# A change to a kernel

A Trainium2 kernel in Tile for eight cores. Each change is traced through the code before it is run; then its result is given, and at the end why.

## The inputs

From the reference program:

~~~python
kernel_name = 'mk_xattn_ffn_d1_seqx_r4_6e8ebe'
~~~

The reference program's inputs, by name, type and shape, before any split over the cores:

~~~text
x: bfloat16 [32, 128, 256]
ctx_1024: bfloat16 [32, 128, 256]
L0_xattn_Wq: bfloat16 [256, 256]
L0_xattn_Wk: bfloat16 [256, 256]
L0_xattn_Wv: bfloat16 [256, 256]
L0_xattn_Wo: bfloat16 [256, 256]
L0_ffn_gate_w: bfloat16 [256, 8]
L0_ffn_w1: bfloat16 [8, 256, 1024]
L0_ffn_w2: bfloat16 [8, 1024, 256]
~~~

## The kernel

This version passes the check below.

~~~python
import concourse.bass as bass
from concourse import mybir
from concourse.replica_groups import get_cc_xor_peer_info
BF = mybir.dt.bfloat16
F32 = mybir.dt.float32
I32 = mybir.dt.int32
I16 = mybir.dt.int16
ET = mybir.EngineType
U32 = mybir.dt.uint32
ACT = mybir.ActivationFunctionType
ALU = mybir.AluOpType
AX = mybir.AxisListType
def input_shard_spec():
    return {
        "x": (("core_a", "core_b", "hbm"), None, None),
        "ctx_1024": (("core_a", "core_b", "hbm"), None, None),
    }
def kernel(tc, ins, outs):
    nc = tc.nc
    x, ctx = ins["x"], ins["ctx_1024"]
    out = outs[0]
    NB = 4
    ND = 15
    NP = 12
    with (
        tc.sbuf_pool(name="big", bufs=1) as big,
        tc.sbuf_pool(name="wk", bufs=3) as wk,
        tc.psum_pool(name="ps", bufs=1) as pp,
    ):
        att_cm = tc.sbuf_pool(name="att", bufs=1)
        att = att_cm.__enter__()
        awk_cm = tc.sbuf_pool(name="awk", bufs=3)
        awk = awk_cm.__enter__()
        def ps(tag, bufs, shape, dt=F32):
            return pp.tile(shape, dt, name=tag, tag=tag, bufs=bufs)
        x_sb = att.tile([128, NB, 256], BF, name="x_sb")
        xv = x.rearrange("b p c -> p b c")
        for i in range(2):
            nc.sync.dma_start(out=x_sb[:, 2 * i:2 * i + 2], in_=xv[:, 2 * i:2 * i + 2])
        c_sb = att.tile([128, NB, 256], BF, name="c_sb")
        nc.scalar.dma_start(out=c_sb[:], in_=ctx.rearrange("b p c -> p b c"))
        wsb = {}
        for i, n in enumerate(("Wk", "Wq", "Wv", "Wo")):
            wsb[n] = att.tile([128, 2, 256], BF, name="sb" + n)
            eng = nc.scalar if i % 2 == 0 else nc.sync
            eng.dma_start(out=wsb[n][:], in_=ins["L0_xattn_" + n].rearrange("(m p) i -> p m i", p=128))
        gw = big.tile([128, 2, 8], BF, name="gw")
        nc.sync.dma_start(out=gw[:], in_=ins["L0_ffn_gate_w"].rearrange("(k p) e -> p k e", p=128))
        w1 = big.tile([128, 8, 2, 1024], BF, name="w1")
        w2 = big.tile([128, 8, 8, 256], BF, name="w2")
        for e in range(8):
            nc.sync.dma_start(out=w1[:, e], in_=ins["L0_ffn_w1"][e].rearrange("(k p) f -> p k f", p=128))
            nc.sync.dma_start(out=w2[:, e], in_=ins["L0_ffn_w2"][e].rearrange("(k p) c -> p k c", p=128))
        ident = big.tile([128, 128], BF, name="ident")
        nc.gpsimd.memset(ident[:], 0.0)
        nc.gpsimd.affine_select(out=ident[:], in_=ident[:], pattern=[[-1, 128]], compare_op=ALU.not_equal,
                                fill=1.0, base=0, channel_multiplier=1)
        pidx = big.tile([128, 1], I32, name="pidx")
        nc.gpsimd.iota(pidx[:], pattern=[[0, 1]], base=0, channel_multiplier=1)
        ones = big.tile([128, 128], BF, name="ones")
        nc.vector.memset(ones[:], 1.0)
        warm = ps("av", 2, [128, 512])
        for i in range(27):
            nc.tensor.matmul(warm[:, 0:128], lhsT=ones[:], rhs=ones[:], start=True, stop=True)
        mhalf = big.tile([128, 2], F32, name="mhalf")
        nc.vector.memset(mhalf[:], -0.5)
        dume = big.tile([128, 1], F32, name="dume")
        nc.scalar.activation(dume[:], mhalf[:, 0:1], ACT.Exp)
        mpad = att.tile([128, NB, 4, 32], BF, name="mpad")
        nc.vector.memset(mpad[:].rearrange("p b r k -> p (b r k)").bitcast(F32), 0.0)
        podd = big.tile([128, 2], I32, name="podd")
        nc.vector.tensor_scalar(podd[:, 0:1], pidx[:], 4, 1, op0=ALU.logical_shift_right, op1=ALU.bitwise_and)
        nc.vector.tensor_scalar(podd[:, 1:2], pidx[:], 31, None, op0=ALU.bitwise_and)
        pmask = big.tile([128, 3], F32, name="pmask")
        nc.vector.tensor_copy(pmask[:, 1:3], podd[:])
        nc.vector.tensor_scalar(pmask[:, 0:1], podd[:, 0:1], -1.0, 1.0, op0=ALU.mult, op1=ALU.add)
        wcol = big.tile([128, 2], F32, name="wcol")
        nc.vector.memset(wcol[:, 0:1], 1.0)
        nc.vector.memset(wcol[0:64, 1:2], 3.0)
        nc.vector.memset(wcol[64:128, 1:2], 4.0)
        def ln_tiles(nm):
            return (big.tile([128, NB, 6], F32, name="st" + nm), big.tile([128, NB, 2], F32, name="mv" + nm),
                    big.tile([128, NB], F32, name="rs" + nm))
        vcopy = nc.vector.tensor_copy
        scopy = nc.scalar.copy
        wT = {n: att.tile([128, 2, 256], BF, name="T" + n) for n in ("Wk", "Wq", "Wv", "Wo")}
        cT = att.tile([128, 2, 512], BF, name="cT")
        def transpose_w(n, eng, tag):
            t = ps(tag, 1, [128, 2, 2, 128], BF)
            for k in range(2):
                for m in range(2):
                    nc.tensor.transpose(t[:, k, m], wsb[n][:, m, k * 128:(k + 1) * 128], ident[:])
            eng(wT[n][:], t[:].rearrange("p k m t -> p k (m t)"))
        xn = att.tile([128, NB, 256], BF, name="xn")
        xT = att.tile([128, 2, 512], BF, name="xT")
        st1, mv1, rs1 = ln_tiles("1")
        for i in range(2):
            bb = slice(2 * i, 2 * i + 2)
            for b in range(2 * i, 2 * i + 2):
                nc.vector.bn_stats(st1[:, b], x_sb[:, b])
                nc.vector.bn_aggr(mv1[:, b], st1[:, b])
            nc.vector.tensor_scalar(rs1[:, bb], mv1[:, bb, 1], 1e-5, None, op0=ALU.add)
            nc.gpsimd.tensor_tensor(rs1[:, bb], rs1[:, bb], mhalf[:], op=ALU.pow)
            for b in range(2 * i, 2 * i + 2):
                nc.vector.tensor_scalar(xn[:, b], x_sb[:, b], mv1[:, b, 0:1], rs1[:, b:b + 1], op0=ALU.subtract, op1=ALU.mult)
        vaug = att.tile([128, NB, 16, 34], BF, name="vaug")
        nc.gpsimd.memset(vaug[:].rearrange("p b h d -> p (b h d)").bitcast(F32), 0.0)
        nc.gpsimd.memset(vaug[0:64, :, :, 16:17], 1.0)
        nc.gpsimd.memset(vaug[64:128, :, :, 33:34], 1.0)
        selr = att.tile([128, 4, 2, 64], BF, name="selr")
        nc.gpsimd.iota(selr[:], pattern=[[2, 4], [1, 2], [0, 64]], base=0, channel_multiplier=0, allow_small_or_imprecise_dtypes=True)
        iota8 = big.tile([128, 8], F32, name="iota8")
        nc.gpsimd.iota(iota8[:], pattern=[[1, 8]], base=0, channel_multiplier=0, allow_small_or_imprecise_dtypes=True)
        umat = big.tile([128, 128], BF, name="umat")
        nc.gpsimd.memset(umat[:], 1.0)
        nc.gpsimd.affine_select(out=umat[:], in_=umat[:], pattern=[[1, 128]], compare_op=ALU.is_gt,
                                fill=0.0, base=0, channel_multiplier=-1)
        iota64 = big.tile([128, 64], BF, name="iota64")
        nc.gpsimd.iota(iota64[:], pattern=[[1, 64]], base=1, channel_multiplier=0, allow_small_or_imprecise_dtypes=True)
        iotad = big.tile([128, ND * 64], I16, name="iotad")
        nc.gpsimd.iota(iotad[:], pattern=[[2, ND * 64]], base=1024, channel_multiplier=0)
        iotat = big.tile([128, 512], I16, name="iotat")
        nc.gpsimd.iota(iotat[:], pattern=[[1, 512]], base=0, channel_multiplier=0)
        thr = big.tile([128, 8], F32, name="thr")
        nc.gpsimd.iota(thr[:], pattern=[[64, 8]], base=64, channel_multiplier=0, allow_small_or_imprecise_dtypes=True)
        e64 = big.tile([128, 8], F32, name="e64")
        nc.gpsimd.iota(e64[:], pattern=[[64, 8]], base=0, channel_multiplier=0, allow_small_or_imprecise_dtypes=True)
        cD = big.tile([128, 8], F32, name="cD")
        nc.gpsimd.iota(cD[:], pattern=[[-64, 8]], base=448, channel_multiplier=0, allow_small_or_imprecise_dtypes=True)
        tri8 = big.tile([128, 8, 8], F32, name="tri8")
        nc.gpsimd.memset(tri8[:], 1.0)
        nc.gpsimd.affine_select(out=tri8[:], in_=tri8[:], pattern=[[1, 8], [-1, 8]], compare_op=ALU.is_ge,
                                fill=0.0, base=0, channel_multiplier=0)
        iotab = big.tile([128, 16], F32, name="iotab")
        nc.gpsimd.iota(iotab[:], pattern=[[1, 16]], base=0, channel_multiplier=0, allow_small_or_imprecise_dtypes=True)
        meta = big.tile([128, NB, 10], BF, name="meta")
        nc.gpsimd.iota(meta[:, :, 0:1], pattern=[[0, NB], [0, 1]], base=0, channel_multiplier=1, allow_small_or_imprecise_dtypes=True)
        nc.gpsimd.iota(meta[:, :, 1:2], pattern=[[128, NB], [0, 1]], base=0, channel_multiplier=0, allow_small_or_imprecise_dtypes=True)
        Eslot = big.tile([128, NP], F32, name="Eslot")
        nc.gpsimd.iota(Eslot[0:64, 0:4], pattern=[[2, 4]], base=0, channel_multiplier=0, allow_small_or_imprecise_dtypes=True)
        nc.gpsimd.iota(Eslot[64:128, 0:4], pattern=[[2, 4]], base=1, channel_multiplier=0, allow_small_or_imprecise_dtypes=True)
        every = big.tile([128, NB, 8, 256], BF, name="every")
        sel = att.tile([128, 4, 128], BF, name="sel")
        nc.vector.tensor_scalar(sel[:], selr[:].rearrange("p g k s -> p g (k s)"), pmask[:, 2:3], -1.0, op0=ALU.is_equal, op1=ALU.mult)
        for k in range(2):
            t = ps("sa", 2, [128, 4, 128], BF)
            for b in range(NB):
                nc.tensor.transpose(t[:, b], c_sb[:, b, k * 128:(k + 1) * 128], ident[:])
            (scopy, vcopy)[k](cT[:, k], t[:].rearrange("p b t -> p (b t)"))
        transpose_w("Wk", scopy, "tr")
        transpose_w("Wq", vcopy, "mm")
        kT = att.tile([128, 2, 2, 512], BF, name="kT")
        qT = att.tile([128, 2, 512], BF, name="qT")
        for m in range(2):
            t = ps("sc", 2, [128, 512])
            for k in range(2):
                nc.tensor.matmul(t[:], lhsT=wT["Wk"][:, k, m * 128:(m + 1) * 128], rhs=cT[:, k], start=k == 0, stop=k == 1)
            for par in range(2):
                if m and par:
                    nc.vector.tensor_scalar(kT[:, m, par], t[:], pmask[:, par:par + 1], None, op0=ALU.mult)
                else:
                    nc.scalar.activation(kT[:, m, par], t[:], ACT.Copy, scale=pmask[:, par:par + 1])
        tx = [ps("av", 2, [128, 1024], BF) for k in range(2)]
        for i in range(2):
            for k in range(2):
                for b in range(2 * i, 2 * i + 2):
                    nc.tensor.transpose(tx[k][:, b * 128:(b + 1) * 128], xn[:, b, k * 128:(k + 1) * 128], ident[:])
        for k in range(2):
            vcopy(xT[:, k], tx[k][:, 0:512])
        for m in range(2):
            t = ps("sa", 2, [128, 512])
            for k in range(2):
                nc.tensor.matmul(t[:], lhsT=wT["Wq"][:, k, m * 128:(m + 1) * 128], rhs=xT[:, k], start=k == 0, stop=k == 1)
            nc.vector.tensor_scalar(qT[:, m], t[:], 0.25, None, op0=ALU.mult)
        transpose_w("Wv", scopy, "tr")
        gm = ps("mm", 1, [128, 8])
        for k in range(2):
            nc.tensor.matmul(gm[:], lhsT=ones[:], rhs=gw[:, k], start=k == 0, stop=k == 1)
        gwc = big.tile([128, 2, 8], BF, name="gwc")
        for k in range(2):
            nc.vector.scalar_tensor_tensor(gwc[:, k], gm[:], -1.0 / 256, gw[:, k], op0=ALU.mult, op1=ALU.add)
        mT = att.tile([128, NB, 128], BF, name="mT")
        ao = att.tile([128, NB, 256], BF, name="ao")
        aoT = att.tile([128, 2, 512], BF, name="aoT")
        x1 = big.tile([128, NB, 256], F32, name="x1")
        nm2 = big.tile([128, NB], F32, name="nm2")
        st2, mv2, rs2 = ln_tiles("2")
        hn = big.tile([128, NB, 256], BF, name="hn")
        x1b = big.tile([128, NB, 256], BF, name="x1b")
        hT = big.tile([128, 2, 512], BF, name="hT")
        pTs = {}
        def bsl(b):
            return slice(b * 128, (b + 1) * 128)
        def rsl(rt):
            return slice(32 * rt, 32 * rt + 32)
        def keep_warm(t, n):
            for _ in range(n):
                nc.tensor.matmul(t, lhsT=ones[:], rhs=ones[:], start=True, stop=True)
        def gen_a(b, rt):
            t = ps("sa", 2, [128, 2, 2, 128])
            for m in range(2):
                nc.tensor.matmul(t[:, m], lhsT=qT[rsl(rt), m, bsl(b)], rhs=kT[rsl(rt), m, :, bsl(b)], start=True, stop=True, tile_position=(32 * rt, 0))
                yield
            nc.vector.tensor_reduce(mpad[:, b, rt, 0:8], t[:].rearrange("p m r (k s) -> p (m r k) s", s=64), axis=AX.X, op=ALU.max)
        def gen_b(b, rt):
            t = ps("sa" if b == NB - 1 and rt >= 2 else "sc", 2, [128, 4, 128])
            for g in range(4):
                m, par = divmod(g, 2)
                nc.tensor.matmul(t[:, g], lhsT=kT[rsl(rt), m, par, bsl(b)], rhs=qT[rsl(rt), m, bsl(b)], start=True, stop=False, tile_position=(32 * rt, 0))
                yield
                nc.tensor.matmul(t[:, g], lhsT=sel[rsl(rt), g], rhs=mT[rsl(rt), b], start=False, stop=True, tile_position=(32 * rt, 0))
                yield
            nc.scalar.activation(pTs[b][:, rt], t[:], ACT.Exp)
        def weave(gens):
            gens = list(gens)
            while gens:
                for g in list(gens):
                    try:
                        next(g)
                    except StopIteration:
                        gens.remove(g)
        def stage_t(b):
            tm = ps("tr", 1, [128, 128], BF)
            nc.tensor.transpose(tm[:], mpad[:, b].rearrange("p r k -> p (r k)"), ident[:])
            nc.vector.tensor_copy(mT[:, b], tm[:])
        def stage_v(b):
            t = ps("mm", 1, [128, 512])
            for k in range(2):
                nc.tensor.matmul(t[:, 0:256], lhsT=cT[:, k, bsl(b)], rhs=wT["Wv"][:, k], start=k == 0, stop=k == 1)
            tv = t[:, 0:256].rearrange("p (h d) -> p h d", d=16)
            nc.scalar.activation(vaug[0:64, b, :, 0:16], tv[0:64], ACT.Copy)
            nc.scalar.activation(vaug[64:128, b, :, 17:33], tv[64:128], ACT.Copy)
        def stage_av(b, n=0):
            ts = []
            for rp in range(2):
                t = ps("av", 2, [128, 8, 2, 17])
                ts.append(t)
                if rp == 0:
                    keep_warm(t[:].rearrange("p j k d -> p (j k d)")[:, 0:128], n)
                for j in range(8):
                    m, r2, par = j // 4, (j // 2) % 2, j % 2
                    rt = rp * 2 + r2
                    h = m * 8 + rt * 2 + par
                    nc.tensor.matmul(t[:, j].rearrange("p k d -> p (k d)"), lhsT=pTs[b][:, rt, m * 2 + par], rhs=vaug[:, b, h], start=True, stop=True)
            recs = []
            for rp in range(2):
                rec = awk.tile([128, 8, 2], F32, name="rec")
                recs.append(rec)
                nc.vector.reciprocal(rec[:], ts[rp][:, :, :, 16])
            for rp in range(2):
                nc.vector.tensor_tensor(recs[rp][:], recs[rp][:], wcol[:].unsqueeze(1).broadcast_to([128, 8, 2]), op=ALU.mult)
            for rp in range(2):
                tmp = awk.tile([128, 8, 2, 16], F32, name="tmp")
                nc.vector.tensor_tensor(tmp[:], ts[rp][:, :, :, 0:16], recs[rp][:].unsqueeze(3).broadcast_to([128, 8, 2, 16]), op=ALU.mult)
                eng = nc.vector if b == NB - 1 and rp else nc.gpsimd
                aov = ao[:, b].rearrange("p (m rp x d) -> p m rp x d", m=2, rp=2, d=16)[:, :, rp]
                tq = tmp[:].rearrange("p (m x) k d -> p m x k d", m=2)
                eng.tensor_tensor(aov, tq[:, :, :, 0], tq[:, :, :, 1], op=ALU.add)
        def stage_ot(b):
            t = ps("tr", 1, [128, 2, 128], BF)
            for k in range(2):
                nc.tensor.transpose(t[:, k], ao[:, b, k * 128:(k + 1) * 128], ident[:])
            nc.scalar.copy(aoT[:, :, bsl(b)], t[:])
        def stage_ow(b):
            t = ps("mm", 1, [128, 512])
            nc.tensor.matmul(t[:, 0:256], lhsT=ident[:], rhs=x_sb[:, b], start=True, stop=False)
            for k in range(2):
                nc.tensor.matmul(t[:, 0:256], lhsT=aoT[:, k, bsl(b)], rhs=wT["Wo"][:, k], start=False, stop=k == 1)
            nc.scalar.copy(x1b[:, b], t[:, 0:256])
            nc.vector.bn_stats(st2[:, b], t[:, 0:256])
            nc.scalar.copy(x1[:, b], t[:, 0:256])
            nc.vector.bn_aggr(mv2[:, b], st2[:, b])
            nc.vector.tensor_scalar(rs2[:, b:b + 1], mv2[:, b, 1:2], 1e-5, None, op0=ALU.add)
            nc.gpsimd.tensor_tensor(rs2[:, b:b + 1], rs2[:, b:b + 1], mhalf[:, 0:1], op=ALU.pow)
        def stage_n(b):
            nc.vector.scalar_tensor_tensor(nm2[:, b:b + 1], mv2[:, b, 0:1], -1.0, rs2[:, b:b + 1], op0=ALU.mult, op1=ALU.mult)
            nc.scalar.activation(hn[:, b], x1[:, b], ACT.Identity, bias=nm2[:, b:b + 1], scale=rs2[:, b:b + 1])
        def stage_h(b, n):
            t = ps("sa", 2, [128, 2, 128], BF) if b else ps("tr", 1, [128, 2, 128], BF)
            keep_warm(t[:].rearrange("p k t -> p (k t)").bitcast(F32), n)
            for k in range(2):
                nc.tensor.transpose(t[:, k], x1b[:, b, k * 128:(k + 1) * 128], ident[:])
            nc.scalar.copy(hT[:, :, bsl(b)], t[:])
        mx = big.tile([128, NB, 8], F32, name="mx")
        mi = big.tile([128, NB, 8], U32, name="mi")
        mf = big.tile([128, NB, 2], F32, name="mf")
        m12 = big.tile([128, NB, 2, 8], F32, name="m12")
        msum = big.tile([128, NB, 8], BF, name="msum")
        wsd = big.tile([128, NB, 2, 8], F32, name="wsd")
        rnk = big.tile([128, NB, 8], F32, name="rnk")
        rm = big.tile([128, NB, 8], BF, name="rm")
        P = big.tile([128, NB, 8 * 64 + ND * 64], BF, name="P")
        def stage_rl(bs, w):
            t = ps("sa", 2, [128, 16, 8])
            keep_warm(t[:].rearrange("p k t -> p (k t)"), w)
            for i, b in enumerate(bs):
                for k in range(2):
                    nc.tensor.matmul(t[:, i], lhsT=hT[:, k, bsl(b)], rhs=gwc[:, k], start=k == 0, stop=k == 1)
            for i, b in enumerate(bs):
                nc.vector.max(mx[:, b], t[:, i])
            for i, b in enumerate(bs):
                nc.vector.max_index(mi[:, b], mx[:, b], t[:, i])
            bb = slice(bs[0], bs[-1] + 1)
            nc.vector.tensor_copy(mf[:, bb], mi[:, bb, 0:2])
            n = len(bs)
            nc.vector.tensor_tensor(m12[:, bb], iota8[:].unsqueeze(1).unsqueeze(1).broadcast_to([128, n, 2, 8]),
                                    mf[:, bb].unsqueeze(3).broadcast_to([128, n, 2, 8]), op=ALU.is_equal)
            nc.vector.tensor_tensor(msum[:, bb], m12[:, bb, 0], m12[:, bb, 1], op=ALU.add)
        def stage_rr(bs, w):
            rt = ps("sa", 2, [128, 16, 8])
            keep_warm(rt[:].rearrange("p k t -> p (k t)"), w)
            r = rt[:, 0:len(bs)]
            for i, b in enumerate(bs):
                for j in range(b):
                    nc.tensor.matmul(r[:, i], lhsT=ones[:], rhs=msum[:, j], start=j == 0, stop=False)
                nc.tensor.matmul(r[:, i], lhsT=umat[:], rhs=msum[:, b], start=b == 0, stop=True)
            bb = slice(bs[0], bs[-1] + 1)
            nc.vector.scalar_tensor_tensor(rm[:, bb], r, 1.0, msum[:, bb], op0=ALU.add, op1=ALU.mult)
            return r
        def stage_rc(bs, r):
            bb = slice(bs[0], bs[-1] + 1)
            nc.vector.tensor_copy(rnk[:, bb], r)
            nc.gpsimd.tensor_tensor(wsd[:, bb, 0], m12[:, bb, 0], m12[:, bb, 1], op=ALU.add)
            nc.gpsimd.tensor_tensor(wsd[:, bb, 1], m12[:, bb, 0], m12[:, bb, 1], op=ALU.subtract)
        def stage_p(b, lo, hi):
            nc.vector.tensor_tensor(P[:, b, lo * 64:hi * 64].rearrange("p (e s) -> p e s", s=64), iota64[:].unsqueeze(1).broadcast_to([128, hi - lo, 64]),
                                    rm[:, b, lo:hi].unsqueeze(2).broadcast_to([128, hi - lo, 64]), op=ALU.is_equal)
        for b in range(NB):
            pTs[b] = awk.tile([128, 4, 4, 128], BF, name="pT", tag="pT")
        def half_a(b, h):
            return [gen_a(b, 2 * h), gen_a(b, 2 * h + 1)] if b < NB else []
        def half_b(b, h):
            return [gen_b(b, 2 * h), gen_b(b, 2 * h + 1)]
        weave(half_a(0, 0))
        weave(half_a(0, 1))
        stage_v(0)
        stage_t(0)
        weave(half_a(1, 0))
        weave(half_b(0, 0) + half_a(1, 1))
        stage_v(1)
        stage_t(1)
        weave(half_b(0, 1) + half_a(2, 0))
        weave(half_b(1, 0) + half_a(2, 1))
        stage_v(2)
        stage_t(2)
        weave(half_b(1, 1) + half_a(3, 0))
        weave(half_b(2, 0) + half_a(3, 1))
        stage_av(0)
        stage_v(3)
        stage_t(3)
        weave(half_b(2, 1))
        stage_av(1)
        transpose_w("Wo", scopy, "tr")
        weave(half_b(3, 0))
        stage_ot(0)
        stage_av(2)
        stage_ow(0)
        weave(half_b(3, 1))
        def pe_ot(b, n):
            t = ps("tr", 1, [128, 2, 128], BF)
            keep_warm(t[:].rearrange("p k t -> p (k t)").bitcast(F32), n)
            for k in range(2):
                nc.tensor.transpose(t[:, k], ao[:, b, k * 128:(k + 1) * 128], ident[:])
            nc.scalar.copy(aoT[:, :, bsl(b)], t[:])
        def pe_ow(b, t, n):
            keep_warm(t[:, 0:128], n)
            nc.tensor.matmul(t, lhsT=ident[:], rhs=x_sb[:, b], start=True, stop=False)
            for k in range(2):
                nc.tensor.matmul(t, lhsT=aoT[:, k, bsl(b)], rhs=wT["Wo"][:, k], start=False, stop=k == 1)
            nc.scalar.copy(x1b[:, b], t)
        def bn(b, t):
            nc.vector.bn_stats(st2[:, b], t)
            nc.vector.bn_aggr(mv2[:, b], st2[:, b])
            nc.vector.tensor_scalar(rs2[:, b:b + 1], mv2[:, b, 1:2], 1e-5, None, op0=ALU.add)
            nc.gpsimd.tensor_tensor(rs2[:, b:b + 1], rs2[:, b:b + 1], mhalf[:, 0:1], op=ALU.pow)
        def nmr(b):
            nc.vector.scalar_tensor_tensor(nm2[:, b:b + 1], mv2[:, b, 0:1], -1.0, rs2[:, b:b + 1], op0=ALU.mult, op1=ALU.mult)
        def hnorm(b):
            nc.scalar.activation(hn[:, b], x1[:, b], ACT.Identity, bias=nm2[:, b:b + 1], scale=rs2[:, b:b + 1])
        def gather_static(b):
            for c in range(2):
                nc.tensor.matmul(gt[c][:], lhsT=hn[:, b, c * 128:(c + 1) * 128], rhs=P[:, b, 0:512], start=b == 0, stop=b == NB - 1)
        with tc.manual_schedule(engines={ET.PE, ET.DVE, ET.Activation, ET.Pool}):
            pe_ot(1, 0)
            stage_h(0, 0)
            stage_av(3, 0)
            t1 = ps("mm", 1, [128, 512])[:, 0:256]
            pe_ow(1, t1, 0)
            pe_ot(2, 0)
            stage_h(1, 0)
            stage_rl([0, 1], 0)
            nc.scalar.copy(x1[:, 1], t1)
            pe_ot(3, 0)
            t2 = ps("av", 2, [128, 256])
            t3 = ps("av", 2, [128, 256])
            pe_ow(2, t2[:], 0)
            pe_ow(3, t3[:], 0)
            bn(1, t1)
            bn(2, t2[:])
            r01 = stage_rr([0, 1], 0)
            stage_h(2, 0)
            stage_h(3, 0)
            nmr(0)
            hnorm(0)
            nc.scalar.copy(x1[:, 2], t2[:])
            nc.scalar.copy(x1[:, 3], t3[:])
            stage_p(0, 0, 8)
            nmr(1)
            hnorm(1)
            stage_rl([2, 3], 0)
            gt = [ps("sc", 2, [128, 512]) for c in range(2)]
            keep_warm(gt[0][:, 0:128], 0)
            gather_static(0)
            stage_p(1, 0, 8)
            r23 = stage_rr([2, 3], 3)
            bn(3, t3[:])
            nmr(2)
            hnorm(2)
            stage_p(2, 0, 8)
            nmr(3)
            hnorm(3)
            stage_p(3, 0, 8)
            idle = [ps("sa", 2, [128, 128]) for _ in range(2)]
            keep_warm(idle[0][:], 2)
            gather_static(1)
            keep_warm(idle[0][:], 4)
            gather_static(2)
            keep_warm(idle[0][:], 2)
            gather_static(3)
            keep_warm(idle[1][:], 4)
            nc.scalar.activation(dume[:], x1[:, 3, 0:1], ACT.Gelu)
        stage_rc([0, 1], r01)
        stage_rc([2, 3], r23)
        awk_cm.__exit__(None, None, None)
        att_cm.__exit__(None, None, None)
        ffn_cm = tc.sbuf_pool(name="ffn", bufs=1)
        ffn = ffn_cm.__enter__()
        fwk_cm = tc.sbuf_pool(name="fwk", bufs=3)
        fwk = fwk_cm.__enter__()
        xg = ffn.tile([128, 2, 8 * 64 + ND * 64], BF, name="xg")
        def gather(lo, hi, engs):
            for c in range(2):
                t = ps("sc", 2, [128, 512])
                for b in range(NB):
                    nc.tensor.matmul(t[:, 0:hi - lo], lhsT=hn[:, b, c * 128:(c + 1) * 128], rhs=P[:, b, lo:hi], start=b == 0, stop=b == NB - 1)
                engs[c](xg[:, c, lo:hi], t[:, 0:hi - lo])
        for lo in (0, 256):
            vcopy(xg[:, 0, lo:lo + 256], gt[0][:, lo:lo + 256])
            scopy(xg[:, 1, lo:lo + 256], gt[1][:, lo:lo + 256])
        nt = ps("mm", 1, [128, 8])
        for b in range(NB):
            nc.tensor.matmul(nt[:], lhsT=ones[:], rhs=msum[:, b], start=b == 0, stop=b == NB - 1)
        cmp = fwk.tile([128, 8, 8], F32, name="cmp")
        nc.vector.tensor_tensor(cmp[:], nt[:].unsqueeze(2).broadcast_to([128, 8, 8]), thr[:].unsqueeze(1).broadcast_to([128, 8, 8]), op=ALU.is_gt)
        ex = fwk.tile([128, 8], F32, name="ex")
        nc.vector.tensor_reduce(ex[:], cmp[:], axis=AX.X, op=ALU.add)
        nc.vector.tensor_tensor(cmp[:], tri8[:], ex[:].unsqueeze(1).broadcast_to([128, 8, 8]), op=ALU.mult)
        incl = fwk.tile([128, 8], F32, name="incl")
        nc.vector.tensor_reduce(incl[:], cmp[:], axis=AX.X, op=ALU.add)
        dd = fwk.tile([128, 8], F32, name="dd")
        nc.vector.tensor_tensor(dd[:], incl[:], ex[:], op=ALU.subtract)
        nc.vector.scalar_tensor_tensor(dd[:], dd[:], 64.0, cD[:], op0=ALU.mult, op1=ALU.add)
        cmb = fwk.tile([128, 16, 8], F32, name="cmb")
        nc.vector.tensor_tensor(cmb[:], incl[:].unsqueeze(1).broadcast_to([128, 16, 8]), iotab[:].unsqueeze(2).broadcast_to([128, 16, 8]), op=ALU.is_le)
        Eb = big.tile([128, 16], F32, name="Eb")
        nc.vector.tensor_reduce(Eb[:], cmb[:], axis=AX.X, op=ALU.add)
        nc.vector.tensor_scalar(Eb[:], Eb[:], 7.0, None, op0=ALU.min)
        Ei = big.tile([1, 16], I32, name="Ei")
        nc.vector.tensor_copy(Ei[:], Eb[0:1])
        wd2 = {}
        for i in range(ND):
            v = nc.values_load(Ei[0:1, i:i + 1], engines=[ET.SP], min_val=0, max_val=7, skip_runtime_bounds_check_because="block experts are clamped to 0..7")
            wd2[i] = fwk.tile([128, 8, 256], BF, name="wd2", tag="wd2", bufs=6)
            nc.sync.dma_start(out=wd2[i][:], in_=w2[:, bass.ds(v, 1)].rearrange("p a k f -> p (a k) f"))
        gg = fwk.tile([128, NB, 8], F32, name="gg")
        nc.vector.scalar_tensor_tensor(gg[:], rnk[:], 64.0, dd[:].unsqueeze(1).broadcast_to([128, NB, 8]), op0=ALU.is_ge, op1=ALU.mult)
        nc.vector.tensor_tensor(rnk[:], rnk[:], e64[:].unsqueeze(1).broadcast_to([128, NB, 8]), op=ALU.add)
        nc.vector.tensor_tensor(gg[:], gg[:], rnk[:], op=ALU.add)
        nc.vector.tensor_tensor(wsd[:], wsd[:], gg[:].unsqueeze(2).broadcast_to([128, NB, 2, 8]), op=ALU.mult)
        cd = fwk.tile([128, NB, 2], F32, name="cd")
        nc.vector.tensor_reduce(cd[:], wsd[:], axis=AX.X, op=ALU.add)
        ncs = fwk.tile([128, NB, 2], F32, name="ncs")
        nc.vector.tensor_scalar(ncs[:], cd[:], -1.0, None, op0=ALU.mult)
        dab = fwk.tile([128, NB], F32, name="dab")
        nc.vector.tensor_tensor(dab[:], ncs[:, :, 1], cd[:, :, 1], op=ALU.max)
        def dynamic_p(lo, hi, bs):
            for b in bs:
                av = fwk.tile([128, 512], I16, name="av", bufs=4)
                nc.scalar.activation(av[:, 0:hi - lo], iotad[:, lo:hi], ACT.Abs, bias=ncs[:, b, 0:1])
                nc.vector.tensor_scalar(P[:, b, 512 + lo:512 + hi], av[:, 0:hi - lo], dab[:, b:b + 1], None, op0=ALU.is_equal)
        dl = fwk.tile([128, NB], F32, name="dl")
        nc.vector.tensor_tensor(dl[:], mx[:, :, 0], mx[:, :, 1], op=ALU.subtract)
        nc.vector.tensor_tensor(dl[:], dl[:], rs2[:], op=ALU.mult)
        ed = fwk.tile([128, NB], F32, name="ed")
        nc.scalar.activation(ed[:], dl[:], ACT.Tanh, scale=0.5)
        wt = fwk.tile([128, 2, NB], F32, name="wt")
        nc.vector.tensor_scalar(wt[:, 0], ed[:], 0.5, 0.5, op0=ALU.mult, op1=ALU.add)
        nc.vector.tensor_scalar(wt[:, 1], ed[:], -0.5, 0.5, op0=ALU.mult, op1=ALU.add)
        c1 = fwk.tile([128, NB, 8], F32, name="c1")
        c2 = fwk.tile([128, NB, 8], F32, name="c2")
        nc.gpsimd.tensor_tensor(c1[:], m12[:, :, 0], wt[:, 0].unsqueeze(2).broadcast_to([128, NB, 8]), op=ALU.mult)
        nc.gpsimd.tensor_tensor(c2[:], m12[:, :, 1], wt[:, 1].unsqueeze(2).broadcast_to([128, NB, 8]), op=ALU.mult)
        nc.gpsimd.tensor_tensor(meta[:, :, 2:10], c1[:], c2[:], op=ALU.add)
        nc.gpsimd.memset(Eslot[64:128, 11:12], 0.0)
        nc.gpsimd.tensor_copy(Eslot[0:64, 4:12], Eb[0:64, 0:16:2])
        nc.gpsimd.tensor_copy(Eslot[64:128, 4:11], Eb[64:128, 1:15:2])
        eoh = fwk.tile([128, NP, 8], F32, name="eoh")
        nc.vector.tensor_tensor(eoh[:], iota8[:].unsqueeze(1).broadcast_to([128, NP, 8]), Eslot[:].unsqueeze(2).broadcast_to([128, NP, 8]), op=ALU.is_equal)
        g = {}
        y = ffn.tile([128, NP, 256], BF, name="y")
        PT = ffn.tile([128, NP, 512], BF, name="PT")
        nc.gpsimd.memset(y[64:128, NP - 1], 0.0)
        nc.gpsimd.memset(PT[64:128, NP - 1], 0.0)
        def layer1(blk, w1e, tag):
            j, h = divmod(blk, 2)
            if h == 0:
                g[j] = fwk.tile([128, 2, 8, 64], BF, name="g", tag="g", bufs=5)
            t = ps(tag, 2, [128, 8, 64])
            for f in range(8):
                for k in range(2):
                    nc.tensor.matmul(t[:, f], lhsT=w1e[:, k, f * 128:(f + 1) * 128], rhs=xg[:, k, blk * 64:(blk + 1) * 64], start=k == 0, stop=k == 1)
            nc.scalar.activation(g[j][:, h], t[:], ACT.Gelu)
        def layer2(j, w2s):
            t = ps(("mm", "tr")[j % 2], 1, [128, 256])
            for f in range(8):
                for h, w2e in enumerate(w2s):
                    nc.tensor.matmul(t[64 * h:64 * h + 64], lhsT=g[j][:, h, f], rhs=w2e[:, f], start=f == 0, stop=f == 7, tile_position=(0, 64 * h))
            n = 64 * len(w2s)
            nc.scalar.copy(y[0:n, j], t[0:n])
        acc = []
        def combine(j, b):
            nc.tensor.matmul(acc[b][:], lhsT=PT[:, j, bsl(b)], rhs=y[:, j], start=j == 0, stop=j == 3)
        layer1(0, w1[:, 0], "sa")
        layer1(1, w1[:, 1], "sa")
        layer1(2, w1[:, 2], "sa")
        dynamic_p(0, 512, (0,))
        layer2(0, [w2[:, 0], w2[:, 1]])
        dynamic_p(0, 512, (1,))
        layer1(3, w1[:, 3], "sa")
        dynamic_p(0, 512, (2,))
        layer1(4, w1[:, 4], "sa")
        dynamic_p(0, 512, (3,))
        layer2(1, [w2[:, 2], w2[:, 3]])
        layer1(5, w1[:, 5], "sa")
        gather(512, 1024, (vcopy, scopy))
        layer1(6, w1[:, 6], "sa")
        layer2(2, [w2[:, 4], w2[:, 5]])
        layer1(7, w1[:, 7], "sa")
        dynamic_p(512, ND * 64, range(NB))
        gather(1024, 1472, (vcopy, scopy))
        mt = ps("mm", 1, [128, NP, 10])
        for j in range(NP):
            n = 128 if j < NP - 1 else 64
            for b in range(NB):
                nc.tensor.matmul(mt[0:n, j], lhsT=P[:, b, j * 128:j * 128 + n], rhs=meta[:, b], start=b == 0, stop=b == NB - 1)
        tok = fwk.tile([128, NP], F32, name="tok")
        mtc = fwk.tile([128, NP, 10], F32, name="mtc")
        nc.vector.memset(mtc[64:128, NP - 1], 0.0)
        nc.vector.tensor_copy(mtc[:, 0:NP - 1], mt[:, 0:NP - 1])
        nc.vector.tensor_copy(mtc[0:64, NP - 1], mt[0:64, NP - 1])
        nc.vector.tensor_tensor(tok[:], mtc[:, :, 0], mtc[:, :, 1], op=ALU.add)
        nc.vector.tensor_tensor(eoh[:], eoh[:], mtc[:, :, 2:10], op=ALU.mult)
        ws = fwk.tile([128, NP], F32, name="ws")
        nc.vector.tensor_reduce(ws[:], eoh[:], axis=AX.X, op=ALU.add)
        def make_pt(j):
            n = 128 if j < NP - 1 else 64
            nc.vector.tensor_scalar(PT[0:n, j], iotat[0:n], tok[0:n, j:j + 1], ws[0:n, j:j + 1], op0=ALU.is_equal, op1=ALU.mult)
        wd = {}
        def fetch(i):
            v = nc.values_load(Ei[0:1, i:i + 1], engines=[ET.DVE], min_val=0, max_val=7, skip_runtime_bounds_check_because="block experts are clamped to 0..7")
            wd[i] = fwk.tile([128, 2, 1024], BF, name="wd1", tag="wd1", bufs=4)
            nc.vector.tensor_copy(wd[i][:].rearrange("p k f -> p (k f)"), w1[:, bass.ds(v, 1)].rearrange("p a k f -> p (a k f)"))
        fetch(0)
        fetch(1)
        layer1(8, wd[0], "sa")
        fetch(2)
        layer1(9, wd[1], "sa")
        fetch(3)
        acc.extend(ps(("av", "sc")[b // 2], 2, [128, 256]) for b in range(NB))
        with tc.manual_schedule(engines={ET.PE}):
            for j in range(4, NP):
                if j + 1 < NP:
                    fb = 2 * (j + 1) - 8
                    layer1(fb + 8, wd[fb], "sa")
                    if fb + 2 < ND:
                        fetch(fb + 2)
                layer2(j, [wd2[i] for i in (2 * j - 8, 2 * j - 7) if i < ND])
                if j + 1 < NP and fb + 1 < ND:
                    layer1(fb + 9, wd[fb + 1], "sa")
                    if fb + 3 < ND:
                        fetch(fb + 3)
                for i in range(2 * (j - 4), min(2 * (j - 4) + 2, NP)):
                    make_pt(i)
                if j == 5:
                    for i in range(3):
                        combine(i, 0)
                if j > 5:
                    combine(j - 2, 0)
            layer2(3, [w2[:, 6], w2[:, 7]])
            combine(NP - 2, 0)
            combine(NP - 1, 0)
            for j in range(3):
                combine(j, 1)
            combine(3, 0)
            for j in (*range(4, NP), 3):
                combine(j, 1)
            for b in (2, 3):
                for j in (0, 1, 2, *range(4, NP), 3):
                    combine(j, b)
        fo = big.tile([128, NB, 256], BF, name="fo")
        for b in range(NB):
            nc.vector.tensor_tensor(fo[:, b], x1[:, b], acc[b][:], op=ALU.add)
        ov = out.rearrange("(r b) p c -> b p r c", r=8)
        with tc.collective(replica_groups=[list(range(8))], shared_outs=[every[:]], sems=NB) as cc:
            for arm in tc.SwitchCoreId([ET.Pool, ET.SP, ET.Activation], n=128):
                r = arm.logical % 8
                if r:
                    peer = get_cc_xor_peer_info(arm.logical, r)
                    for b in range(NB):
                        cc.remote_dma(every[:, b, r], fo[:, b], remote_sem=cc.sems[b], pid=peer.peer_pid,
                                      routing_id=peer.peer_routing_id, dma_engine_mask=peer.peer_dma_mask)
                else:
                    cc.wait_entry_barrier(synchronizes=[every[:]])
                    inc = sum(bin(get_cc_xor_peer_info(arm.logical ^ q, q).peer_dma_mask).count("1") for q in range(1, 8))
                    for b in range(NB):
                        nc.scalar.copy(every[:, b, 0], fo[:, b])
                        cc.wait_inc(cc.sems[b], inc, acquire=[every[:, b]])
                        nc.sync.dma_start(out=ov[b], in_=every[:, b])
        fwk_cm.__exit__(None, None, None)
        ffn_cm.__exit__(None, None, None)
~~~

## The check

Each version is built for the chip and then run in the instruction-level simulator with its race detector on. The run must end, and the outputs must be finite and agree with the reference within bounds. A version can fail by a data race, a semaphore race, a deadlock, NaN or inf, wrong values, a read of memory that it has not written, or a refusal by the build. The simulator fills memory that was never written with NaN and refuses most reads of bytes that still belong to an earlier tile. Tile gives a tile its slot at its first write; tiles of one tag take their slots in the order in which the code first writes them, while other ready work may be reordered; a deadlock over slots is found when the kernel is built.

## Change 1, to the kernel above

~~~diff
--- before.py
+++ after.py
@@ -115,8 +115,8 @@
         nc.gpsimd.memset(umat[:], 1.0)
         nc.gpsimd.affine_select(out=umat[:], in_=umat[:], pattern=[[1, 128]], compare_op=ALU.is_gt,
                                 fill=0.0, base=0, channel_multiplier=-1)
-        iota64 = big.tile([128, 64], BF, name="iota64")
-        nc.gpsimd.iota(iota64[:], pattern=[[1, 64]], base=1, channel_multiplier=0, allow_small_or_imprecise_dtypes=True)
+        iota64 = big.tile([128, 64, 8], BF, name="iota64")
+        nc.gpsimd.iota(iota64[:], pattern=[[1, 64], [0, 8]], base=1, channel_multiplier=0, allow_small_or_imprecise_dtypes=True)
         iotad = big.tile([128, ND * 64], I16, name="iotad")
         nc.gpsimd.iota(iotad[:], pattern=[[2, ND * 64]], base=1024, channel_multiplier=0)
         iotat = big.tile([128, 512], I16, name="iotat")
@@ -322,9 +322,9 @@
             nc.vector.tensor_copy(rnk[:, bb], r)
             nc.gpsimd.tensor_tensor(wsd[:, bb, 0], m12[:, bb, 0], m12[:, bb, 1], op=ALU.add)
             nc.gpsimd.tensor_tensor(wsd[:, bb, 1], m12[:, bb, 0], m12[:, bb, 1], op=ALU.subtract)
-        def stage_p(b, lo, hi):
-            nc.vector.tensor_tensor(P[:, b, lo * 64:hi * 64].rearrange("p (e s) -> p e s", s=64), iota64[:].unsqueeze(1).broadcast_to([128, hi - lo, 64]),
-                                    rm[:, b, lo:hi].unsqueeze(2).broadcast_to([128, hi - lo, 64]), op=ALU.is_equal)
+        def stage_p(b):
+            nc.vector.tensor_tensor(P[:, b, 0:512].rearrange("p (s e) -> p s e", e=8), iota64[:],
+                                    rm[:, b].unsqueeze(1).broadcast_to([128, 64, 8]), op=ALU.is_equal)
         for b in range(NB):
             pTs[b] = awk.tile([128, 4, 4, 128], BF, name="pT", tag="pT")
         def half_a(b, h):
@@ -375,8 +375,8 @@
             nc.gpsimd.tensor_tensor(rs2[:, b:b + 1], rs2[:, b:b + 1], mhalf[:, 0:1], op=ALU.pow)
         def nmr(b):
             nc.vector.scalar_tensor_tensor(nm2[:, b:b + 1], mv2[:, b, 0:1], -1.0, rs2[:, b:b + 1], op0=ALU.mult, op1=ALU.mult)
-        def hnorm(b):
-            nc.scalar.activation(hn[:, b], x1[:, b], ACT.Identity, bias=nm2[:, b:b + 1], scale=rs2[:, b:b + 1])
+        def hnorm(b, src):
+            nc.scalar.activation(hn[:, b], src, ACT.Identity, bias=nm2[:, b:b + 1], scale=rs2[:, b:b + 1])
         def gather_static(b):
             for c in range(2):
                 nc.tensor.matmul(gt[c][:], lhsT=hn[:, b, c * 128:(c + 1) * 128], rhs=P[:, b, 0:512], start=b == 0, stop=b == NB - 1)
@@ -400,34 +400,31 @@
             r01 = stage_rr([0, 1], 0)
             stage_h(2, 0)
             stage_h(3, 0)
+            bn(3, t3[:])
             nmr(0)
-            hnorm(0)
+            hnorm(0, x1[:, 0])
+            stage_rl([2, 3], 0)
+            nmr(1)
+            hnorm(1, x1[:, 1])
+            stage_p(0)
+            nmr(2)
+            hnorm(2, t2[:])
+            r23 = stage_rr([2, 3], 0)
+            nmr(3)
+            hnorm(3, t3[:])
+            gt = [ps("sc", 2, [128, 512]) for c in range(2)]
+            gather_static(0)
+            stage_p(1)
+            gather_static(1)
+            stage_p(2)
+            stage_p(3)
+            idle = [ps("sa", 2, [128, 128]) for _ in range(2)]
+            keep_warm(idle[0][:], 4)
+            gather_static(2)
+            gather_static(3)
+            keep_warm(idle[1][:], 4)
             nc.scalar.copy(x1[:, 2], t2[:])
             nc.scalar.copy(x1[:, 3], t3[:])
-            stage_p(0, 0, 8)
-            nmr(1)
-            hnorm(1)
-            stage_rl([2, 3], 0)
-            gt = [ps("sc", 2, [128, 512]) for c in range(2)]
-            keep_warm(gt[0][:, 0:128], 0)
-            gather_static(0)
-            stage_p(1, 0, 8)
-            r23 = stage_rr([2, 3], 3)
-            bn(3, t3[:])
-            nmr(2)
-            hnorm(2)
-            stage_p(2, 0, 8)
-            nmr(3)
-            hnorm(3)
-            stage_p(3, 0, 8)
-            idle = [ps("sa", 2, [128, 128]) for _ in range(2)]
-            keep_warm(idle[0][:], 2)
-            gather_static(1)
-            keep_warm(idle[0][:], 4)
-            gather_static(2)
-            keep_warm(idle[0][:], 2)
-            gather_static(3)
-            keep_warm(idle[1][:], 4)
             nc.scalar.activation(dume[:], x1[:, 3, 0:1], ACT.Gelu)
         stage_rc([0, 1], r01)
         stage_rc([2, 3], r23)
@@ -444,9 +441,10 @@
                 for b in range(NB):
                     nc.tensor.matmul(t[:, 0:hi - lo], lhsT=hn[:, b, c * 128:(c + 1) * 128], rhs=P[:, b, lo:hi], start=b == 0, stop=b == NB - 1)
                 engs[c](xg[:, c, lo:hi], t[:, 0:hi - lo])
-        for lo in (0, 256):
-            vcopy(xg[:, 0, lo:lo + 256], gt[0][:, lo:lo + 256])
-            scopy(xg[:, 1, lo:lo + 256], gt[1][:, lo:lo + 256])
+        for lo in (0, 4):
+            for c, eng in ((0, vcopy), (1, scopy)):
+                eng(xg[:, c, lo * 64:lo * 64 + 256].rearrange("p (e s) -> p e s", s=64),
+                    gt[c][:].rearrange("p (s e) -> p e s", e=8)[:, lo:lo + 4])
         nt = ps("mm", 1, [128, 8])
         for b in range(NB):
             nc.tensor.matmul(nt[:], lhsT=ones[:], rhs=msum[:, b], start=b == 0, stop=b == NB - 1)
@@ -552,7 +550,7 @@
         for j in range(NP):
             n = 128 if j < NP - 1 else 64
             for b in range(NB):
-                nc.tensor.matmul(mt[0:n, j], lhsT=P[:, b, j * 128:j * 128 + n], rhs=meta[:, b], start=b == 0, stop=b == NB - 1)
+                nc.tensor.matmul(mt[0:n, j], lhsT=P[:, b, 0:512].rearrange("p (s e) -> p e s", e=8)[:, 2 * j:2 * j + 2] if j < 4 else P[:, b, j * 128:j * 128 + n], rhs=meta[:, b], start=b == 0, stop=b == NB - 1)
         tok = fwk.tile([128, NP], F32, name="tok")
         mtc = fwk.tile([128, NP, 10], F32, name="mtc")
         nc.vector.memset(mtc[64:128, NP - 1], 0.0)
~~~

### Trace

**1. Hunks in order.**
- `iota64` becomes `[128, 64, 8]` BF, with iota pattern `[[1, 64], [0, 8]]`, base 1.
- `stage_p(b)` writes `P[:, b, 0:512]` viewed as `(s e)` and loses `lo, hi`.
- `hnorm(b, src)` takes its source as an argument.
- The tail of the manual block is reordered. `bn(3)` moves up, and `hnorm` 2 and 3 read PSUM `t2`/`t3` (tag `av`). The `x1` copies of 2 and 3 move to the end, and several keep-warm matmuls go.
- The copies `gt` -> `xg` unpermute `(s e)` into `(e s)`.
- The `mt` matmul takes a strided view of `P` as `lhsT` for `j < 4`.

**2. `iota64` contents and space.** Element (s, e) is s + 1 for all e, and the values 1..64 are exact in bf16. The tile grows from 128 to 1024 bytes per partition, +896. The later phase is the larger.
- `big`: `w1`+`w2` 65536, `every` 16384, `P` 11776, `x1` 4096, `hn`, `x1b`, `hT`, `fo` 8192, `iotad` and `iotat` 2944, `iota64` 1024, three 128-wide matrices 768, small tiles about 2400. That is about 113100.
- `ffn`: 5888 + 6144 + 12288 = 24320.
- `fwk`: 24576 + 16384 + 10240 + 4096 + about 7300 = about 62600.

The total is about 200000, against the about 208 KiB that the Trainium skill's SBUF page gives as usable. More than 12 KB remain.

**3. `stage_p` values.** Does the new layout hold the same one-hot data? The output at s*8 + e is `(s + 1 == rm[b, e])`. The old output at e*64 + s was the same test. `rm[:, b].unsqueeze(1).broadcast_to([128, 64, 8])` has step 0 over s and unit step over e, which is right. Ranks above 64 may round in bf16, but none rounds down to 64 or less, so no false match appears. All three shapes are [128, 64, 8], and both inputs are in SBUF from partition 0, so their quadrants agree. Every call passes one argument: `stage_p(0)` to `stage_p(3)`.

**4. Who reads `P[:, b, 0:512]`?** `gather_static` reads all 512 columns as `rhs`, so `gt[c]` holds column s*8 + e. `mt` reads it for j = 0..3. `dynamic_p` writes from 512 up, and the calls of `gather` start at 512. No other reader keeps the old order.

**5. `gt` -> `xg`.** For lo = 0, the view of `gt[c]` as `p e s`, sliced `[:, 0:4]`, is [128, 4, 64], with element (e, s) at s*8 + e. The destination `xg[:, c, 0:256]` as `(e s)` is [128, 4, 64]. For lo = 4, the destination is 256:512 and the experts are 4..7. So `xg` column e*64 + s is expert e, slot s, as `layer1(blk)` reads with `blk * 64`. A strided PSUM read of fp32 is legal for VectorE and ScalarE. Bank `gt[0]` is read only by `vcopy` and `gt[1]` only by `scopy`, so two readers never meet in one bank.

**6. `mt` operand.** For j = 0 the `lhsT` view is experts 0:2, shape [128, 2, 64], with steps 1 and 8. Its columns run e*64 + s, so output partitions 0..63 are expert 0 and 64..127 expert 1, matching `Eslot[0:64, 0:4]` = 2j and `Eslot[64:128, 0:4]` = 2j + 1. For j = 3 the slice is 6:8. n is 128 there, so 128 weights meet 128 output rows. Is a stationary operand with two free dimensions legal? The partition is dim 0 and later dims are element steps, which the SBUF page of the Trainium skill describes as a general operand form and measured for the stationary operand. The step of 8 lies inside the column-step range for fast weight load. Whether a builder check demands a flat `lhsT` is not printed; this remains a small risk.

**7. `hnorm` from PSUM.** `hnorm(2, t2[:])` reads fp32 [128, 256] written by `pe_ow(2, t2[:], 0)`, and `t3` likewise. ScalarE may read PSUM. `bn(2)` and `bn(3)` on DVE read the same banks as the ACT copies to `x1b`, and Tile serialises two engines in one bank. Both `av` slots stay held until the late copies `nc.scalar.copy(x1[:, 2], t2[:])` and its partner. The next PSUM tiles of tag `av` are `acc[0]` and `acc[1]`, far later; the `av` inside `dynamic_p` is a tile of `fwk` in SBUF. `x1[:, 0]` comes from `stage_ow(0)` and `x1[:, 1]` from the copy out of `t1`, both earlier.

**8. Statistics.** `nmr(3)` reads `mv2` and `rs2` column 3, which `bn(3, t3[:])` now writes before `nmr(0)`. `nmr(2)` follows `bn(2)`. No column is read before its writer. `x1[:, 3]` is copied before the Gelu on `dume` reads it and before `fo`.

**9. Slots of `sa`.** First writes run h(1), rl01, rr01, h(2), h(3), rl23, rr23, `idle[0]`, `idle[1]`. `r01` lives until `stage_rc([0, 1], r01)`, after the block, so h(2), h(3), rl23 and rr23 pass through the other slot. h(2) and h(3) are freed by ACT copies and rl23 by DVE `max_index`. Then `r23` is held too, so `idle[0]` waits for the DVE copy of `r01` in `stage_rc`. Could DVE be stuck before it? The last DVE work in the block is `stage_p(2)` and `stage_p(3)`, which need `rm` from rr23, issued on PE before `idle[0]`. DVE therefore reaches `stage_rc` without the idle matmuls, and both slots come free.

**10. Engine order in the block.** PE: rr01, h2, h3, rl23, rr23, gather 0, gather 1, idle, gather 2, gather 3, idle. ACT: the `hT` copies of 2 and 3, `hnorm` 0..3, the `x1` copies, Gelu. DVE: `bn(3)`, `nmr(0)`, rl23, `nmr(1)`, `stage_p(0)`, `nmr(2)`, `rm` of rr23, `nmr(3)`, `stage_p` 1..3. rl23 on PE needs the `hT` copies, which stand before `hnorm(0)`. `hnorm(1)` needs `nmr(1)`, after rl23's DVE work, which needs nothing later on ACT. rr23 needs `msum` from rl23. Gather 0 needs `hn[:, 0]` and `P[:, 0]`, and gather 1 needs `stage_p(1)`, which waits for no gather. Apart from the `idle` slot wait traced in step 9, every edge points backwards, so there is no cycle.

**11. Accumulation in `gt`.** Two `sc` slots mean two banks, one group each, with `start=b == 0` and b = 0..3 in order. The interposed idle matmuls go to `sa` banks, so their clears do not reach `gt`. The removed `keep_warm(gt[0][:, 0:128], 0)` had count 0.

**12. Weighing.** No data, order, slot or space fault was found. The riskiest new access is the two-dimensional strided `lhsT` in `mt`; its indexing is closed by `[:, 2 * j:2 * j + 2]` against `Eslot`, with only an unseen builder check left. The next is `hnorm` from `t2`/`t3`, closed by their slots being reused only at `acc`. The forecast is that the version passes.

Verdict before the run: it passes the check (chance of passing: 85 in 100).

### Result

The version was refused by the build.

~~~text
AssertionError: matmul: the stationary operand (lhsT) lowers to [[5888, 128], [1, 2], [8, 64]], which must be a [K, M] pattern with exactly one free dimension (got 3 dims including the partition dim); slice or rearrange lhsT so its free dims merge (the compiler back end: "RHS AP can only have one free dimension")
~~~

## Trying a fix

The message refuses an lhsT of [[5888, 128], [1, 2], [8, 64]]. It is the change's `mt` operand for `j < 4`: 5888 is the row of `P` (4 * 1472), step 1 over 2 experts, step 8 over 64 slots. After `stage_p` stores `(s e)`, the slice `[:, 2 * j:2 * j + 2]` leaves two free dims that cannot merge. Step 6 raised this check only as an open risk. The repair must keep rows 0..63 as expert 2j and 64..127 as 2j + 1, with one free dim per operand. One expert alone lowers to 64 columns of step 8, so two groups of 64 rows, placed as in `layer2`, supply that and keep the `(s e)` layout, with no copy of `P`. Every other printed `lhsT` has one free dim.

~~~diff
--- before.py
+++ after.py
@@ -550,6 +550,11 @@
         for j in range(NP):
             n = 128 if j < NP - 1 else 64
-            for b in range(NB):
-                nc.tensor.matmul(mt[0:n, j], lhsT=P[:, b, 0:512].rearrange("p (s e) -> p e s", e=8)[:, 2 * j:2 * j + 2] if j < 4 else P[:, b, j * 128:j * 128 + n], rhs=meta[:, b], start=b == 0, stop=b == NB - 1)
+            if j < 4:
+                for h in range(2):
+                    for b in range(NB):
+                        nc.tensor.matmul(mt[64 * h:64 * h + 64, j], lhsT=P[:, b, 0:512].rearrange("p (s e) -> p e s", e=8)[:, 2 * j + h], rhs=meta[:, b], start=b == 0, stop=b == NB - 1, tile_position=(0, 64 * h))
+            else:
+                for b in range(NB):
+                    nc.tensor.matmul(mt[0:n, j], lhsT=P[:, b, j * 128:j * 128 + n], rhs=meta[:, b], start=b == 0, stop=b == NB - 1)
         tok = fwk.tile([128, NP], F32, name="tok")
         mtc = fwk.tile([128, NP, 10], F32, name="mtc")
~~~

Each new `lhsT` is [128, 64] with the single free step 8, and its output starts at partition 0 or 64 with the `tile_position` form that `layer2` already uses. Each group runs b = 0..3 before the next starts, so a `start` clears no open sum. The change adds 16 matmuls and no space. The remaining risk is a slot or ordering fault in the reordered manual block, hidden until now by the refusal; the trace found none. Chance of passing: 87 in 100.

The patched version passed the check.

The run confirms that the builder takes the one-expert `lhsT` at step 8 and that the values agree; the patched version was not run on a chip. The patch cures the fault for the check and keeps the `(s e)` layout, giving up only the single 128-row matmul per pair and `b` for `j < 4`. The cause's "one free dim per operand" is too wide: the message asks this of the stationary operand.

## Why change 1 failed

The rule that decides the case comes from the message: the stationary operand is a [K, M] pattern whose free dims must merge into one. Merging the two experts of a pair would need an outer step of 8*64 = 512, and theirs is 1. In the kernel before the change, `P[:, b, j * 128:j * 128 + n]` was a contiguous run of columns, which protected this line.

On a chip. The build refuses this version, so no program exists and nothing reaches a chip.

The trace in hindsight. Step 6 went wrong. It asked "Is a stationary operand with two free dimensions legal?", wrote down the exact steps 1 and 8, and then leaned on the SBUF page's description of a general operand encoding, setting the builder check aside as "a small risk". That page describes what an operand can encode and, for the stationary operand, measures only reads with a later step of one row; it does not promise that the builder accepts every such pattern as weights. The fast-weight-load step range it cited bears on speed, not on legality. Step 12 named this access as the riskiest, closed only its indexing and left "only an unseen builder check", yet forecast a pass; that check was the one that refused.

The printed code showed the contrast: each other `lhsT`, such as `w1e[:, k, f * 128:(f + 1) * 128]` or `sel[rsl(rt), g]`, has one free dimension, while among the matmuls multi-dimensional views stood only in `rhs` and in outputs.

The pass of the patched version bears out the forecast for the reordered block, whose slots and order step 9 and step 10 had traced.

To carry over. When a layout change turns a matmul's `lhsT` into a strided view, work out its [step, count] pairs and test whether the free dimensions merge into one; a pattern accepted as `rhs` or as an output does not show that the builder takes it as the stationary operand.
